# A change to a kernel

A Trainium2 kernel in raw Bass. Each change is traced through the code before it is run; then its result is given, and at the end why.

## The inputs

From the reference program:

~~~python
kernel_name = 'mk_recurrent_d1_jaxref_r4_51abd4'
~~~

The reference program's inputs, by name, type and shape:

~~~text
L0_attn_x: float32 [1, 2048, 512]
L0_attn_Wq: float32 [512, 2048]
L0_attn_bq: float32 [2048]
L0_attn_Wk: float32 [512, 512]
L0_attn_bk: float32 [512]
L0_attn_Wv: float32 [512, 512]
L0_attn_bv: float32 [512]
L0_attn_Wo: float32 [2048, 512]
L0_attn_bo: float32 [512]
L0_ffn_gate_w: float32 [32, 512]
L0_ffn_bias: float32 [32]
L0_ffn_w_gate: float32 [32, 256, 512]
L0_ffn_w_up: float32 [32, 256, 512]
L0_ffn_w_down: float32 [32, 512, 256]
L0_ffn_sg: float32 [256, 512]
L0_ffn_su: float32 [256, 512]
L0_ffn_sd: float32 [512, 256]
~~~

## The kernel

This version passes the check below. Parts that the changes do not touch are left out, as marked.

~~~python
from contextlib import ExitStack
import numpy as np
import concourse.bass as bass
from concourse import mybir
F32 = mybir.dt.float32
F32R = mybir.dt.float32r
BF16 = mybir.dt.bfloat16
U32 = mybir.dt.uint32
ACT = mybir.ActivationFunctionType
ALU = mybir.AluOpType
AX = mybir.AxisListType
P = 128
T, C = 2048, 512
HEADS, KV, HD = 16, 4, 128
G = HEADS // KV
E, K, CAP = 32, 6, 192
I = 256
NT, NC = T // P, C // P
TG, NG = 512, T // 512
# ... lines 20 to 26 left out
ROPED = HEADS + KV
UNITS = [4 * (r + 1) for r in range(NG)]
BEFORE = [sum(UNITS[:r]) for r in range(NG)]
HU = sum(UNITS)
# ... lines 31 to 52 left out
def project(nc, ins, d, keep, block):
    with ExitStack() as ctx:
        sb = lambda n, s, dt=F32: ctx.enter_context(nc.sbuf_tensor(n, s, dt, align_bytes=64))
        sem = keep["semaphore"]
# ... lines 57 to 63 left out
        t1, row_out = sb("t1", [P, NG, TG]), sb("row_out", [P, 4, C])
# ... lines 65 to 82 left out
        wk, dk = sb("wk", [P, K, NT]), sb("dk", [P, K, NT])
        wsum, wrec = sb("wsum", [P, NT]), sb("wrec", [P, NT])
        scat = sb("scat", [P, K, NT], U32)
# ... lines 86 to 93 left out
        held = sb("held", [P, K, NT])
# ... lines 95 to 108 left out
        row_stored = [sem(f"row_stored{k}") for k in range(4)]
# ... lines 110 to 112 left out
        zero_ready, table_cleared, scattered = sem("zero_ready"), sem("table_cleared"), sem("scattered")
# ... lines 114 to 120 left out
        down_psum, down_evicted = sem("down_psum"), sem("down_evicted")
# ... lines 122 to 130 left out
        xv = ins["x"].rearrange("(n p) c -> p n c", p=P)
        xnv = d["xn"].rearrange("(n p) c -> p n c", p=P)
        @block.sync
        def _(sp):
            sp.dma_start(xn[:, 0:2, :], xv[:, 0:2, :]).then_inc(x_half_loaded, 16)
            sp.dma_start(xn[:, 2:4, :], xv[:, 2:4, :]).then_inc(x_loaded[0], 16)
            sp.dma_start(cst[:, :], ins["cst"]).then_inc(const_loaded, 16)
            sp.dma_start(wv[:, :, :], ins["wv"]).then_inc(wv_loaded, 16)
            for q in range(1, NG):
                sp.dma_start(xn[:, 4 * q:4 * q + 4, :], xv[:, 4 * q:4 * q + 4, :]).then_inc(x_loaded[q], 16)
            sp.dma_start(rope[:, :, :], ins["rope"]).then_inc(rope_loaded, 16)
            for b in range(2):
                sp.dma_start(w_raw[:, b, :], ins["wqk"][b]).then_inc(w_loaded[b], 16)
# ... lines 144 to 147 left out
            sp.dma_start(d["slot_token"].rearrange("(p n) o -> p (n o)", p=P), zero_u[:, :]).then_inc(table_cleared, 16)
            for t in range(NT):
                sp.wait_ge(v_evicted, t + 1)
                sp.dma_start(d["v"][t * P:(t + 1) * P, :], row_out[:, t % 4, :]).then_inc(row_stored[t % 4], 16)
            sp.wait_ge(xn_stored, 16 * NG)
            sp.wait_ge(xt_psum, NT)
            sp.dma_start(sgu, ins["sgu"]).then_inc(shared_loaded, 16)
            sp.dma_start(sdn, ins["sdn"]).then_inc(shared_loaded, 16)
            for u in range(NG):
                sp.sem_inc(rot_stored[u], 16)
            def store(n):
                for u in range(NG):
                    sp.wait_ge(rot_ready, 4 * n + u + 1)
                    sp.dma_start(d["qk"][bass.ds(n, 1), :, u * TG:(u + 1) * TG], t1[:, u:u + 1, :])\
                      .then_inc(rot_stored[u], 16)
            with sp.Fori(0, PAIRS - 1) as i:
                for b in range(2):
                    store(2 * i + b)
                    sp.dma_start(w_raw[:, b:b + 1, :], ins["wqk"][bass.ds(2 * i + b + 2, 1)].rearrange("a p c -> p a c"))\
                      .then_inc(w_loaded[b], 16)
            store(ROPED - 2)
            store(ROPED - 1)
# ... lines 170 to 172 left out
        def _(pool):
# ... lines 174 to 192 left out
            for t in range(NT):
                for k in range(K):
                    pool.indirect_dma_start(
                        d["slot_token"], bass.IndirectOffsetOnAxis(ap=scat[:, k, t:t + 1], axis=0),
                        tok[:, t:t + 1], None, bounds_check=E * CAP - 1, oob_is_err=False).then_inc(scattered, 16)
# ... lines 198 to 216 left out
        def _(act):
            act.dma_start(gw[:, :, :], ins["gate_w"]).then_inc(gw_loaded, 16)
            act.dma_start(bv[:, :], ins["bv"].rearrange("a c -> (a c)").partition_broadcast(2)).then_inc(small_loaded, 16)
            act.dma_start(keep["bias_row"][:, :], ins["bo"].rearrange("a c -> (a c)").partition_broadcast(P)).then_inc(bias_loaded, 16)
            act.dma_start(ebias[:, :], ins["ebias"].partition_broadcast(P)).then_inc(small_loaded, 16)
            act.dma_start(tok[:, :], ins["tok"]).then_inc(tok_loaded, 16)
# ... lines 223 to 234 left out
            def value_rows(t):
                act.wait_ge(v_psum, t + 1)
                if t >= 4:
                    act.wait_ge(row_stored[t % 4], 16 * (t // 4))
# ... lines 239 to 269 left out
            with act.Fori(0, PAIRS - 1) as i:
# ... lines 271 to 283 left out
            for g in range(NG):
                if g + 1 < NG:
                    silu(g + 1)
                for r in range(4):
                    t = 4 * g + r
                    act.wait_ge(down_psum, t + 1)
                    act.wait_ge(row_stored[t % 4], 16 * (4 + t // 4))
                    nc.scalar.activation(row_out[:, t % 4, :], p_v[:, t % 2, :], ACT.Copy).then_inc(down_evicted, 1)
                    act.wait_ge(down_evicted, t + 1)
                    act.dma_start(d["shared"][t * P:(t + 1) * P, :], row_out[:, t % 4, :]).then_inc(row_stored[t % 4], 16)
        @block.vector
        def _(dve):
# ... lines 296 to 387 left out
            for k in range(K):
# ... lines 389 to 391 left out
            for k in range(2, K - 1):
                link(v.tensor_tensor(rc, rc, hot(k), ALU.add))
            link(v.tensor_tensor(sel_b[:, :, :], rc, hot(K - 1), ALU.add))
# ... lines 395 to 399 left out
            for k in range(K):
# ... lines 401 to 406 left out
            for k in range(K):
# ... lines 408 to 429 left out
            with dve.Fori(0, HEADS // 2) as i:
                head(2 * i, 0, QSCALE, True)
                head(2 * i + 1, 1, QSCALE, True)
            with dve.Fori(HEADS // 2, PAIRS - 1) as i:
# ... lines 434 to 449 left out
            for k in range(2, K):
# ... lines 451 to 454 left out
            for k in range(K):
# ... lines 456 to 458 left out
        def _(pe):
# ... lines 460 to 516 left out
            with pe.Fori(0, PAIRS) as i:
# ... lines 518 to 548 left out
    return {"turned": rot_ready, "row_stored": row_stored, "scattered": scattered, "xn_stored": xn_stored, "wv_ready": wv_ready,
            "shared_ready": shared_ready, "down_psum": down_psum, "down_evicted": down_evicted, "bias_loaded": bias_loaded}
def attention_parts(nc, keep):
    with ExitStack() as ctx:
        sb = lambda n, s, dt=F32: ctx.enter_context(nc.sbuf_tensor(n, s, dt, align_bytes=64))
        m = {"prob": sb("prob", [P, HU * TG])}
        m |= {n: sb(n, [P, PRING, TG], F32R) for n in ("pt_hi", "pt_lo")}
        m |= {n: sb(n, [P, 2, TG]) for n in ("inv_cols", "head_out")}
        m |= {"mask": sb("mask", [P, TG]), "chunk_min": sb("chunk_min", [P, NRING, 4]), "row_min": sb("row_min", [P, NRING]),
              "chunk_sum": sb("chunk_sum", [P, NG, 4, NG])}
        m |= {n: sb(n, [P, NG, 4]) for n in ("row_sum", "inv_sum")}
    return m
def attend(nc, ins, d, keep, block, early, parts, mlp):
    JU = G * HU
    SRING, TRING = 5, 2
    LAG = 2
# ... lines 565 to 568 left out
    OPENING = 8
    sem = keep["semaphore"]
    band = lambda k: keep["bands"][:, k, :]
    q_raw, k_raw = (keep["pair_raw"][:, b, :].rearrange("p (r n) -> p r n", r=NG) for b in range(2))
    v_raw = keep["rows_raw"][:, :].rearrange("p (n c) -> p n c", c=HD)
    token_rows = keep["rows_raw"][0:HALF, :].rearrange("p (b h c) -> p b h c", b=2, h=2)
    q_hi, k_hi = keep["left"][:, :], keep["right"][:, 0:T]
    q_lo, k_lo = band(2), band(3)
    v_hi, v_lo = (band(k).rearrange("p (n c) -> p n c", c=HD) for k in range(2))
    prob, pt_hi, pt_lo, inv_cols, head_out, mask, chunk_min, row_min, chunk_sum, row_sum, inv_sum = (
        parts[n] for n in ("prob", "pt_hi", "pt_lo", "inv_cols", "head_out", "mask", "chunk_min", "row_min", "chunk_sum", "row_sum",
                           "inv_sum"))
    cst = keep["cst"]
    ident, ones = cst[:, C_ID:C_ID + P], cst[:, C_ONES:C_ONES + P]
    p_s, p_t, p_o = keep["psum"][:, 0:5, :], keep["psum"][:, 5:7, :], keep["psum"][:, 7, :]
    mask_ready, diagonal_seen = sem("mask_ready"), sem("diagonal_seen")
    q_loaded = [sem(f"q_loaded{r}") for r in range(NG)]
    k_loaded = [sem(f"k_loaded{r}") for r in range(NG)]
    v_loaded = [sem(f"v_loaded{r}") for r in range(NG)]
    split_hi = sem("split_hi")
    q_split, k_split, v_split = sem("q_split"), sem("k_split"), sem("v_split")
    scores_ready, min_chain, min_ready, exp_done = sem("scores_ready"), sem("min_chain"), sem("min_ready"), sem("exp_done")
    bank_filled, pt_hi_ready, pt_ready = sem("bank_filled"), sem("pt_hi_ready"), sem("pt_ready")
    sum_chain, inv_ready, inv_stored = sem("sum_chain"), sem("inv_ready"), sem("inv_stored")
    cols_loaded = [sem(f"cols_loaded{b}") for b in range(2)]
    pv_done, out_ready = sem("pv_done"), sem("out_ready")
    index_loaded = sem("index_loaded")
    out_stored = [sem(f"out_stored{b}") for b in range(2)]
    SCORE_CREDIT, PV_CREDIT = HU, 16
    groups = [(g, r) for g in range(G) for r in range(NG)]
    def rows(g, r):
        return [(i, 16 * g + 4 * r + i, r + 1) for i in range(4)]
    def chunk_index(g, r, i, c):
        return HU * g + BEFORE[r] + i * (r + 1) + c
    def first_key(r, i, c):
        return TG * c - (TG // 2 if i == 0 and c == r > 0 else 0)
    def width(r, i, c):
        return (first_key(r, i, c + 1) if c < r else TG * r + P * (i + 1)) - first_key(r, i, c)
    def prob_at(r, i, key):
        return TG * (BEFORE[r] + i * (r + 1)) + key
    def unit_index(g, r, k):
        return HU * g + BEFORE[r] + k
    def first_row(r, k):
        return max(0, k - 4 * r)
    chunks = [(g, r, i, c) for g in range(G + 1) for r in range(NG) for i in range(4) for c in range(r + 1)]
    opening = [("chunk", *c) for c in chunks[:AHEAD - HOLD]]
    def turns(more):
        made = AHEAD - HOLD
        for u, (g, r, k) in enumerate((g, r, k) for g, r in groups for k in range(UNITS[r])):
            if k == LAG - 1 and (g, r) != groups[0]:
                yield "out", *groups[NG * g + r - 1], 0
            yield "unit", g, r, k
            if not more and u == JU - OPENING:
                yield ("experts",)
            want = u + 1 + AHEAD - HOLD + sum(u >= a for a in EXTRA)
            want = min(want, JU) if u + 1 + AHEAD - HOLD < JU else u + 1 + AHEAD - HOLD
            for c in chunks[made:want] if more or made < JU else []:
                yield "chunk", *c
            made = max(made, want)
        yield "out", *groups[-1], 0
    def late_chunks():
        return chunks[AHEAD - HOLD - EXP_LAG:AHEAD - HOLD]
    def for_each_head(engine, do):
        for j in range(KV):
            do(j, j < KV - 1)
    @block.sync
    def _(sp):
        def load(j, g, r):
            if g == 0:
                sp.wait_ge(k_split, 4 * j + r + 1)
                sp.dma_start(k_raw[:, r:r + 1, :], d["qk"][bass.ds(HEADS + j, 1), :, r * TG:(r + 1) * TG]
                             .rearrange("a p n -> p a n")).then_inc(k_loaded[r], 16)
            sp.wait_ge(q_split, 16 * j + 4 * g + r + 1)
            sp.dma_start(q_raw[:, r:r + 1, :], d["qk"][bass.ds(G * j + g, 1), :, r * TG:(r + 1) * TG]
                         .rearrange("a p n -> p a n")).then_inc(q_loaded[r], 16)
            if g == 0:
                sp.wait_ge(v_split, 4 * j + r + 1)
                sp.dma_start(v_raw[:, 4 * r:4 * r + 4, :],
                             d["v"].rearrange("(n p) c -> p n c", p=P)[:, 4 * r:4 * r + 4, bass.ds(j * HD, HD)])\
                  .then_inc(v_loaded[r], 16)
# ... lines 649 to 668 stand in the diff
            blocks = lambda m: m.rearrange("p (a b) -> p a b", b=P) if len(m.shape) == 2 else m
            nc.gpsimd.tensor_tensor(blocks(hi), blocks(raw), ones.unsqueeze(1).to_broadcast([P, TG // P, P]),
                                    ALU.mult).then_inc(split_hi, 1)
            pool.wait_ge(split_hi, count)
            nc.gpsimd.tensor_tensor(lo, raw, hi.bitcast(F32), ALU.subtract).then_inc(done, 1)
        for s in (q_split, k_split, v_split):
            pool.sem_inc(s, 4)
        pool.sem_inc(scores_ready, SCORE_CREDIT)
        pool.sem_inc(pv_done, PV_CREDIT)
        pool.sem_inc(exp_done, SRING)
        pool.sem_inc(pt_ready, TRING)
        pool.sem_inc(out_ready, 2)
        pool.sem_inc(inv_stored, 16 * NG)
        for b in range(2):
            pool.sem_inc(out_stored[b], 16)
        for name in ("x_psum", "gu_ready", "gu_done", "y_done", "in_ready", "dn_ready"):
            pool.sem_inc(mlp[name], 2)
        for b in range(2):
            pool.sem_inc(mlp["stored"][b], 16)
        pool.sem_inc(mlp["y_evicted"], 1)
        pool.wait_ge(early["turned"], 4 * ROPED)
        pool.wait_ge(early["shared_ready"], NC + 1)
        with pool.Fori(0, KV) as j:
            at = [0]
            def nth():
                at[0] += 1
                return 24 * j + at[0]
            def queries(g, r):
                cols = slice(r * TG, (r + 1) * TG)
                pool.wait_ge(q_loaded[r], 64 * j + 16 * g + 16)
                pool.wait_ge(scores_ready, JU * j + HU * g - HU + BEFORE[r] + UNITS[r] + SCORE_CREDIT)
                split(q_hi[:, cols], q_lo[:, cols], q_raw[:, r, :], q_split, nth())
            def keys(r):
                cols = slice(r * TG, (r + 1) * TG)
                pool.wait_ge(k_loaded[r], 16 * j + 16)
                pool.wait_ge(scores_ready, JU * j + SCORE_CREDIT)
                split(k_hi[:, cols], k_lo[:, cols], k_raw[:, r, :], k_split, nth())
            def values(r):
                pool.wait_ge(v_loaded[r], 16 * j + 16)
                pool.wait_ge(pv_done, JU * j - UNITS[NG - 1] + 4 * r + 4 + PV_CREDIT)
                split(v_hi[:, 4 * r:4 * r + 4, :], v_lo[:, 4 * r:4 * r + 4, :],
                      v_raw[:, 4 * r:4 * r + 4, :], v_split, nth())
            queries(0, 0)
            keys(0)
            queries(0, 1)
            keys(1)
            for r in range(2, NG):
                keys(r)
                queries(0, r)
            for g, r in groups[NG:]:
                queries(g, r)
                if g == 1:
                    values(r)
        pool.wait_ge(v_split, 4 * KV + 4)
        pool.wait_ge(index_loaded, 16)
        pool.wait_ge(early["xn_stored"], 16 * NG)
        for e in range(2):
            for h in range(2):
                pool.indirect_dma_start(token_rows[:, e, h, :], None, d["xn"],
                                        bass.IndirectOffsetOnAxis(ap=keep["index"][:, 2 * e + h:2 * e + h + 1], axis=0),
                                        bounds_check=T - 1, oob_is_err=False).then_inc(mlp["gathered"][e], 16)
        pool.wait_ge(scores_ready, JU * KV + SCORE_CREDIT)
        for e in range(2):
            whole = lambda m: m.rearrange("p c (u v) -> p (c u) v", v=P)
            pool.wait_ge(mlp["gu_loaded"][e], 16)
            nc.gpsimd.tensor_tensor(whole(mlp["gu_hi"][e]), whole(mlp["gu_raw"][:, e, :, :]),
                                    ones.unsqueeze(1).to_broadcast([P, NC * 2 * I // P, P]), ALU.mult).then_inc(split_hi, 1)
            pool.wait_ge(split_hi, 24 * KV + e + 1)
            nc.gpsimd.tensor_tensor(mlp["gu_lo"][e], mlp["gu_raw"][:, e, :, :], mlp["gu_hi"][e].bitcast(F32),
                                    ALU.subtract).then_inc(mlp["first_gu"], 1)
    @block.scalar
    def _(act):
        def head(j, more, begin=False):
            late = [] if begin else late_chunks()
            def exp(g, r, i, c):
                row, m, w = 16 * g + 4 * r + i, chunk_index(g, r, i, c), width(r, i, c)
                if c == 0:
                    act.wait_ge(min_ready, 64 * j + row + 1)
                at = prob_at(r, i, first_key(r, i, c))
                nc.scalar.activation(prob[:, at:at + w], p_s[:, m % SRING, 0:w], ACT.Exp,
                                     bias=row_min[:, row % NRING:row % NRING + 1], scale=-1.0,
                                     accum_out=chunk_sum[:, r, i, c:c + 1]).then_inc(exp_done, 1)
            def chunk(g, r, i, c):
                late.append((g, r, i, c))
# ... lines 753 to 791 stand in the diff
        for_each_head(act, head)
    @block.vector
    def _(dve):
        v = nc.vector
        dve.wait_ge(early["down_psum"], NT)
        v.memset(mask[:, 0:TG - P], 0.0).then_inc(mask_ready, 1)
        v.tensor_copy(mask[:, TG - P:TG], cst[:, C_MASK:C_MASK + P]).then_inc(mask_ready, 1)
        dve.wait_ge(mask_ready, 2)
        def head(j, more, begin=False):
            def chunk(g, r, i, c):
                m, row = chunk_index(g, r, i, c), 16 * g + 4 * r + i
                dve.wait_ge(scores_ready, JU * j + m + 1 + SCORE_CREDIT)
                s = p_s[:, m % SRING, 0:width(r, i, c)]
                least = row_min[:, row % NRING:row % NRING + 1]
                part = chunk_min[:, row % NRING, c:c + 1]
                if c < r:
                    v.tensor_reduce(part, s, AX.X, ALU.min).then_inc(min_chain, 1)
                    return
                masked = lambda into, floor: v.tensor_tensor_reduce(s, s, mask[:, TG - width(r, i, c):TG], 1.0, floor,
                                                                    ALU.add, ALU.min, into)
                if r == 0:
                    dve.sem_inc(diagonal_seen, 1)
                    masked(least, 3e38).then_inc(min_ready, 1)
                    return
                made = (HU - 2 * UNITS[0]) * (4 * j + g) + sum(4 * n + (n > 1) * 4 for n in range(1, r)) + i * (r + (r > 1))
                dve.wait_ge(min_chain, made + r)
                dve.sem_inc(diagonal_seen, 1)
                if r == 1:
                    masked(least, chunk_min[:, row % NRING, 0:1]).then_inc(min_ready, 1)
                    return
                masked(part, 3e38).then_inc(min_chain, 1)
                dve.wait_ge(min_chain, made + r + 1)
                v.tensor_reduce(least, chunk_min[:, row % NRING, 0:r + 1], AX.X, ALU.min).then_inc(min_ready, 1)
            def unit(g, r, k):
                m, x = unit_index(g, r, k), P * first_row(r, k)
                if k == 0:
                    inverse(g, r)
                dve.wait_ge(pt_hi_ready, JU * j + m + 1)
                v.tensor_tensor(pt_lo[:, m % PRING, x:TG], p_t[:, m % TRING, x:TG],
                                pt_hi[:, m % PRING, x:TG].bitcast(F32), ALU.subtract).then_inc(pt_ready, 1)
            def inverse(g, r):
                n = 4 * g + r
                dve.wait_ge(exp_done, JU * j + BEFORE[r] + HU * g + UNITS[r] + SRING)
                v.tensor_reduce(row_sum[:, r, :], chunk_sum[:, r, :, 0:r + 1], AX.X, ALU.add).then_inc(sum_chain, 1)
                dve.wait_ge(sum_chain, 16 * j + n + 1)
                dve.wait_ge(inv_stored, 16 * (16 * j + n + 1))
                v.reciprocal(inv_sum[:, r, :], row_sum[:, r, :]).then_inc(inv_ready, 1)
            def out(g, r, _):
                n = 4 * g + r
                dve.wait_ge(cols_loaded[n % 2], 16 * (8 * j + n // 2 + 1))
                dve.wait_ge(pv_done, JU * j + unit_index(g, r, UNITS[r] - 1) + 1 + PV_CREDIT)
                dve.wait_ge(out_stored[n % 2], 16 * (8 * j + n // 2) + 16)
                v.tensor_tensor(head_out[:, n % 2, :].rearrange("p (i q) -> p i q", i=4), p_o.rearrange("p (i q) -> p i q", i=4),
                                inv_cols[:, n % 2, :].rearrange("p (q i) -> p i q", i=4), ALU.mult).then_inc(out_ready, 1)
            do = {"chunk": chunk, "unit": unit, "out": out, "experts": lambda: mlp["rest_of_tokens"](dve, 0, 0)}
            for what, *at in opening if begin else turns(more):
                do[what](*at)
        head(0, True, begin=True)
        for_each_head(dve, head)
    @block.tensor
    def _(pe):
        def head(j, more, begin=False):
            waiting = []
            def chunk(g, r, i, c):
                m, w = chunk_index(g, r, i, c), width(r, i, c)
                if i == 0 and c == 0:
                    pe.wait_ge(q_split, 16 * j + 4 * g + r + 1 + 4)
                    if g % G == 0:
                        pe.wait_ge(k_split, 4 * j + g + r + 1 + 4)
                pe.wait_ge(exp_done, JU * j + m + 1)
                a, keys = slice((4 * r + i) * P, (4 * r + i + 1) * P), slice(first_key(r, i, c), first_key(r, i, c) + w)
                out = p_s[:, m % SRING, 0:w]
                nc.tensor.matmul(out, q_hi[:, a], k_hi[:, keys], start=True, stop=False)
                nc.tensor.matmul(out, q_hi[:, a], k_lo[:, keys], start=False, stop=False)
                nc.tensor.matmul(out, q_lo[:, a], k_hi[:, keys], start=False, stop=True).then_inc(scores_ready, 1)
            def multiply(g, r, k):
                m, x = unit_index(g, r, k), P * first_row(r, k)
                if g == 0 and k % 4 == 0 and k // 4 == r:
                    pe.wait_ge(v_split, 4 * j + r + 1 + 4)
                if k == 0:
                    pe.wait_ge(out_ready, 16 * j + 4 * g + r + 2)
                pe.wait_ge(pt_ready, JU * j + m + 1 + TRING)
                last = three_passes(nc, p_o[:, x:TG], v_hi[:, k, :], v_lo[:, k, :],
                                    pt_hi[:, m % PRING, x:TG], pt_lo[:, m % PRING, x:TG], k == 0, k == UNITS[r] - 1)
                last.then_inc(pv_done, 1)
            def unit(g, r, k):
                m = unit_index(g, r, k)
                pe.wait_ge(pt_ready, JU * j + m + 1)
                for i in range(first_row(r, k), 4):
                    if k == 0:
                        pe.wait_ge(exp_done, JU * j + chunk_index(g, r, i, r) + 1 + SRING)
                    at = prob_at(r, i, k * P)
                    last = nc.tensor.transpose(p_t[:, m % TRING, i * P:(i + 1) * P], prob[:, at:at + P], ident)
                last.then_inc(bank_filled, 1)
                waiting.append((g, r, k))
                if len(waiting) > LAG:
                    multiply(*waiting.pop(0))
            def first_tokens():
                pe.wait_ge(exp_done, JU * KV + SRING)
                mlp["turn_tokens"](pe, 0, 0)
            do = {"chunk": chunk, "unit": unit, "out": lambda *_: None, "experts": first_tokens}
            for what, *at in opening if begin else turns(more):
# ... lines 894 to 896 left out
        head(0, True, begin=True)
        pe.wait_ge(early["down_evicted"], NT)
        for_each_head(pe, head)
    return {"bank_filled": (bank_filled, JU * KV), "pv_done": (pv_done, JU * KV + PV_CREDIT), "out_ready": (out_ready, 16 * KV + 2),
            "out_stored": [(s, 16 + 16 * KV * len(groups) // 2) for s in out_stored]}
# ... lines 902 to 904 left out
def expert_parts(nc, keep):
    sem = keep["semaphore"]
    both = lambda n: [sem(f"{n}{b}") for b in range(2)]
    band = lambda k: keep["bands"][:, k, :]
    m = {"index": keep["index"], "rows": keep["rows_raw"][0:HALF, :].rearrange("p (b h c) -> p b h c", b=2, h=2),
         "gu_raw": keep["pair_raw"][:, :, :].rearrange("p b (c n) -> p b c n", c=NC)}
# ... lines 911 to 914 left out
    with ExitStack() as ctx:
        sb = lambda n, s, dt=F32: ctx.enter_context(nc.sbuf_tensor(n, s, dt, align_bytes=64))
        m |= {"dn_raw": sb("dn_raw", [P, 2, NI, C]), "et": sb("et", [P, 2, NC, 2, CAP], F32R), "sums": sb("sums", [P, 2, 2, NI * CAP]),
# ... lines 918 to 924 left out
    m |= {n: both(n) for n in ("gathered", "gu_loaded", "dn_loaded", "stored")}
# ... lines 926 to 950 left out
def experts(nc, ins, d, keep, block, early, attention, mlp, mix):
    index, rows, gu_raw, gu_hi, gu_lo, dn_raw, dn_hi, dn_lo, et, sums, low, silu, inner, in_hi, in_lo = (
        mlp[n] for n in ("index", "rows", "gu_raw", "gu_hi", "gu_lo", "dn_raw", "dn_hi", "dn_lo", "et", "sums", "low", "silu", "inner",
                         "in_hi", "in_lo"))
    rows_out, wo_raw, wo_hi, wo_lo, p_x, p_gu, p_y = (mlp[n] for n in ("rows_out", "wo_raw", "wo_hi", "wo_lo", "p_x", "p_gu", "p_y"))
    gathered, gu_loaded, dn_loaded, stored = (mlp[n] for n in ("gathered", "gu_loaded", "dn_loaded", "stored"))
    wo_loaded, wo_hi_ready, wo_ready, gu_hi_ready, gu_ready, dn_hi_ready, dn_ready = (
        mlp[n] for n in ("wo_loaded", "wo_hi_ready", "wo_ready", "gu_hi_ready", "gu_ready", "dn_hi_ready", "dn_ready"))
    x_psum, et_ready, gu_done, low_copied, gate_summed, up_summed = (
        mlp[n] for n in ("x_psum", "et_ready", "gu_done", "low_copied", "gate_summed", "up_summed"))
    silu_ready, inner_ready, in_hi_ready, in_ready, y_done, y_evicted = (
        mlp[n] for n in ("esilu_ready", "inner_ready", "in_hi_ready", "in_ready", "y_done", "y_evicted"))
# ... lines 963 to 965 left out
    def _(sp):
        def load(e, b):
            sp.wait_ge(gu_ready, e - 1)
            sp.dma_start(gu_raw[:, b, :, :], ins["wgu"][bass.ds(e, 1)].rearrange("e p c n -> p (e c) n")).then_inc(gu_loaded[b], 16)
        sp.wait_ge(*attention["bank_filled"])
        sp.dma_start(wo_raw[:, :, :], ins["wo"][:, HEADS - 1:HEADS, :]).then_inc(wo_loaded, 16)
        for b in range(2):
            sp.wait_ge(mlp["first_gu"], b + 1)
            load(2 + b, b)
        sp.wait_ge(wo_ready, 1)
        sp.dma_start(wo_raw[:, :, :], ins["wo"][:, 0:1, :]).then_inc(wo_loaded, 16)
        with sp.Fori(1, E // 2 - 1) as i:
            for b in range(2):
                load(2 * i + b + 2, b)
            sp.wait_ge(wo_ready, i + 1)
            sp.dma_start(wo_raw[:, :, :], ins["wo"][:, bass.ds(i, 1), :]).then_inc(wo_loaded, 16)
        for k in range(4):
            sp.wait_ge(early["row_stored"][k], 16 * 8)
        for b in range(2):
            sp.wait_ge(*attention["out_stored"][b])
# ... lines 986 to 989 left out
        for b in range(2):
            sp.dma_start(mix["shared"][:, b, :], d["shared"][b * P:(b + 1) * P, :]).then_inc(mix["shared_loaded"][b], 16)
            sp.dma_start(mix["x"][:, b, :], ins["x"][b * P:(b + 1) * P, :]).then_inc(mix["x_loaded"][b], 16)
    @block.gpsimd
    def _(pool):
        pool.sem_inc(mix["s_done"], CR)
        for e in range(E):
            b = e % 2
            if e + 2 < E:
                pool.wait_ge(x_psum, e + 1 + CR)
                for h in range(2):
                    at = 2 * (e + 2) + h
                    pool.indirect_dma_start(rows[:, b, h, :], None, d["xn"],
                                            bass.IndirectOffsetOnAxis(ap=index[:, at:at + 1], axis=0),
                                            bounds_check=T - 1, oob_is_err=False).then_inc(gathered[b], 16)
            pool.wait_ge(dn_hi_ready, e + 1)
            nc.gpsimd.tensor_tensor(dn_lo[:, b, :, :], dn_raw[:, b, :, :], dn_hi[:, b, :, :].bitcast(F32),
                                    ALU.subtract).then_inc(dn_ready, 1)
            if e == 0:
                for b in range(2):
                    pool.wait_ge(*attention["out_stored"][b])
# ... lines 1011 to 1016 left out
    def _(act):
        def weights(e, b):
            act.wait_ge(gu_loaded[b], 8 * (e - b) + 16)
            act.wait_ge(gu_done, e + 1)
            nc.scalar.activation(gu_hi[b], gu_raw[:, b, :, :], ACT.Copy).then_inc(gu_hi_ready, 1)
# ... lines 1022 to 1032 left out
        def store(e, b):
            act.wait_ge(y_evicted, e + 1 + 1)
            act.dma_start(d["expert"].rearrange("(e p h) c -> e p h c", h=2, p=HALF)[bass.ds(e, 1)]
                          .rearrange("e p h c -> p (e h) c"), rows_out[:, b, :, :]).then_inc(stored[b], 16)
        def down_weights(e, b):
            act.wait_ge(dn_loaded[b], 8 * (e - b) + 16)
            act.wait_ge(y_done, e + 1)
            nc.scalar.activation(dn_hi[:, b, :, :], dn_raw[:, b, :, :], ACT.Copy).then_inc(dn_hi_ready, 1)
        def load_down(e, b):
            act.wait_ge(dn_ready, e + 1)
            act.dma_start(dn_raw[:, b, :, :], ins["wdn"][bass.ds(e, 1)].rearrange("e p c n -> p (e c) n")).then_inc(dn_loaded[b], 16)
        def project_weights(h, count):
            act.wait_ge(wo_loaded, 16 * count)
            nc.scalar.activation(wo_hi[:, bass.ds(h, 1), :], wo_raw[:, :, :], ACT.Copy).then_inc(wo_hi_ready, 1)
        def step(e, b, weights_ahead, tokens_ahead):
            lows(e, b)
            if tokens_ahead:
                mlp["round_tokens"](act, e + 1, 1 - b)
# ... lines 1051 to 1054 left out
            store(e - 1, 1 - b)
# ... lines 1056 to 1062 left out
        mlp["round_tokens"](act, 1, 1)
# ... lines 1064 to 1068 left out
        with act.Fori(0, PAIRS) as i:
# ... lines 1070 to 1079 left out
        store(E - 2, 0)
        mix["round_heads"](act, 1, 1)
        evict(E - 1, 1)
        store(E - 1, 1)
    @block.vector
    def _(dve):
        v = nc.vector
        def weights(e, b):
            dve.wait_ge(gu_hi_ready, e - 1)
            v.tensor_tensor(gu_lo[b], gu_raw[:, b, :, :], gu_hi[b].bitcast(F32), ALU.subtract).then_inc(gu_ready, 1)
# ... lines 1090 to 1104 left out
        def step(e, b, weights_ahead, tokens_ahead):
            add(e, b)
            if tokens_ahead:
                mlp["rest_of_tokens"](dve, e + 1, 1 - b)
# ... lines 1109 to 1112 left out
        with dve.Fori(0, PAIRS) as i:
# ... lines 1114 to 1119 left out
    def _(pe):
# ... lines 1121 to 1142 left out
        def step(e, b, tokens_ahead):
            gate_up(e, b)
            if tokens_ahead:
                mlp["turn_tokens"](pe, e + 1, 1 - b)
            down(e - 1, 1 - b)
        pe.wait_ge(mlp["first_gu"], 1)
        gate_up(0, 0)
        mlp["turn_tokens"](pe, 1, 1)
        pe.wait_ge(*attention["out_ready"])
        pe.wait_ge(mlp["first_gu"], 2)
        with pe.Fori(0, PAIRS) as i:
# ... lines 1154 to 1159 left out
def mix_parts(nc, keep):
    sem = keep["semaphore"]
# ... lines 1162 to 1167 left out
    with ExitStack() as ctx:
        sb = lambda n, s, dt=F32: ctx.enter_context(nc.sbuf_tensor(n, s, dt, align_bytes=64))
        m["chosen"] = sb("chosen", [P, 2, K, C])
# ... lines 1171 to 1180 left out
def combine(nc, ins, d, keep, out, block, early, mlp, m):
# ... lines 1182 to 1189 left out
    wo_hi, wo_lo = mlp["wo_hi"], mlp["wo_lo"]
# ... lines 1191 to 1194 left out
    def _(sp):
        def load_heads(t, b):
            sp.wait_ge(o_ready, t + 1)
            sp.dma_start(o_raw[:, b, :, :], d["o"][bass.ds(t, 1)].rearrange("a p h n -> p (a h) n")).then_inc(o_loaded[b], 16)
        def load_shared(t, b):
            sp.wait_ge(mix_chain, K * (t - 2) + 1)
            sp.dma_start(shared[:, b, :], d["shared"][bass.ds(t * P, P), :]).then_inc(shared_loaded[b], 16)
        def load_x(t, b):
            sp.wait_ge(result_ready, t - 1 + BANKS)
            sp.dma_start(x[:, b, :], ins["x"][bass.ds(t * P, P), :]).then_inc(x_loaded[b], 16)
        def store(t, b):
            sp.wait_ge(result_ready, t + 1 + BANKS)
            sp.dma_start(out[bass.ds(t * P, P), :], result[:, b, :]).then_inc(written[b], 16)
        def step(t, b, heads_ahead):
# ... lines 1209 to 1211 left out
            store(t, b)
# ... lines 1213 to 1215 left out
        with sp.Fori(0, NT // 2 - 2) as i:
# ... lines 1217 to 1220 left out
        for b in range(2):
            store(NT - 2 + b, b)
# ... lines 1223 to 1225 left out
    def _(pool):
        pool.sem_inc(turned, 1)
        pool.wait_ge(cleared, 2)
        for b in range(2):
            pool.wait_ge(mlp["stored"][b], 16 * (E // 2) + 16)
        with pool.Fori(0, NT // 2) as i:
            for b in range(2):
                pool.wait_ge(slot_ready, 2 * i + b + 1)
                turn(nc, tick, keep["cst"], turned, 2 * i + b)
                for k in range(K):
                    pool.indirect_dma_start(chosen[:, b, k, :], None, d["expert"],
                                            bass.IndirectOffsetOnAxis(ap=slot[:, b, k:k + 1], axis=0),
                                            bounds_check=E * CAP - 1, oob_is_err=False).then_inc(chosen_loaded[b], 16)
    @block.scalar
    def _(act):
        def gates(t, b):
            act.wait_ge(mix_chain, K * t + K)
            nc.scalar.activation(gate[:, b, :], mixed[:, b, :], ACT.Silu).then_inc(gate_ready, 1)
        with act.Fori(0, NT // 2 - 1) as i:
# ... lines 1245 to 1250 left out
    def _(dve):
# ... lines 1252 to 1255 left out
        def blend(t, b):
            dve.wait_ge(shared_loaded[b], 8 * (t - b) + 16)
            dve.wait_ge(chosen_loaded[b], 8 * K * (t - b) + 16 * K)
            dve.wait_ge(weight_ready, t + 1)
            for k in range(K):
                if k:
                    dve.wait_ge(mix_chain, K * t + k)
                v.scalar_tensor_tensor(mixed[:, b, :], chosen[:, b, k, :], weight[:, b, k:k + 1],
                                       mixed[:, b, :] if k else shared[:, b, :], ALU.mult, ALU.add).then_inc(mix_chain, 1)
        def next_slots(t, b):
            if not (isinstance(t, int) and t < 2):
                dve.wait_ge(mix_chain, K * (t - 1))
            v.tensor_copy(weight[:, b, :], keep["weight"][:, :, bass.ds(t, 1)].rearrange("p k t -> p (k t)")).then_inc(weight_ready, 1)
            v.tensor_copy(slot[:, b, :], keep["slot"][:, :, bass.ds(t, 1)].rearrange("p k t -> p (k t)")).then_inc(slot_ready, 1)
# ... lines 1270 to 1286 left out
        dve.wait_ge(early["bias_loaded"], 16)
# ... lines 1288 to 1292 left out
        dve.wait_ge(mlp["dn_ready"], E + CR)
# ... lines 1294 to 1297 left out
        with dve.Fori(0, NT // BANKS - 1) as i:
# ... lines 1299 to 1303 left out
    def _(pe):
        with pe.Fori(0, NT // BANKS) as i:
# ... lines 1306 to 1313 left out
def build(nc, ins, out):
    d = {
        "xn": nc.dram_tensor("xn_rows", (T, C), F32).ap(),
        "qk": nc.dram_tensor("qk_heads", (ROPED, P, T), F32).ap(),
        "v": nc.dram_tensor("v_rows", (T, KV * HD), F32).ap(),
        "o": nc.dram_tensor("o_heads", (NT, P, HEADS, P), F32).ap(),
        "inv": nc.dram_tensor("inverse_sums", (KV * G * NG, TG), F32).ap(),
        "slot_token": nc.dram_tensor("slot_token", (E * CAP, 1), U32).ap(),
        "expert": nc.dram_tensor("expert_rows", (E * CAP, C), F32).ap(),
        "shared": nc.dram_tensor("shared_rows", (T, C), F32).ap(),
    }
    with ExitStack() as ctx:
        sb = lambda n, s, dt=F32: ctx.enter_context(nc.sbuf_tensor(n, s, dt, align_bytes=64))
        keep = {"cst": sb("cst", [P, C_END]), "slot": sb("slot", [P, K, NT], U32), "weight": sb("weight", [P, K, NT]),
                "slot_now": sb("slot_now", [P, 2, K], U32), "weight_now": sb("weight_now", [P, 2, K]), "tick": sb("tick", [1, 1]),
                "index": sb("index", [HALF, 2 * E], U32)}
# ... lines 1330 to 1332 left out
                 "semaphore": lambda n: ctx.enter_context(nc.semaphore(n))}
        block = ctx.enter_context(nc.Block())
        early = project(nc, ins, d, keep, block)
        nc.disable_value_cache = True
        keep |= {"bands": sb("bands", [P, 4, T], F32R), "left": sb("left", [P, T], F32R), "right": sb("right", [P, T + 2], F32R)}
        parts, mlp, mix = attention_parts(nc, keep), expert_parts(nc, keep), mix_parts(nc, keep)
        attention = attend(nc, ins, d, keep, block, early, parts, mlp)
        experts(nc, ins, d, keep, block, early, attention, mlp, mix)
        combine(nc, ins, d, keep, out, block, early, mlp, mix)
def lay_out(L0_attn_x, L0_attn_Wq, L0_attn_bq, L0_attn_Wk, L0_attn_bk, L0_attn_Wv, L0_attn_bv, L0_attn_Wo,
# ... lines 1343 to 1346 left out
    wq = np.asarray(L0_attn_Wq).reshape(C, G, KV, HD).transpose(2, 1, 0, 3).reshape(HEADS, C, HD)
    wk = np.asarray(L0_attn_Wk).reshape(C, KV, HD).transpose(1, 0, 2)
    w = np.concatenate([wq, wk])[:, :, split]
    bq = np.asarray(L0_attn_bq).reshape(G, KV, HD).transpose(1, 0, 2).reshape(HEADS, HD)
    b = np.concatenate([bq, np.asarray(L0_attn_bk).reshape(KV, HD)])[:, split]
# ... lines 1352 to 1357 left out
    return {
# ... lines 1359 to 1366 left out
        "wgu": a(np.concatenate([rows(L0_ffn_w_gate), rows(L0_ffn_w_up)], axis=3)),
        "wdn": a(rows(L0_ffn_w_down)),
# ... lines 1369 to 1374 left out
def kernel(**inputs):
# ... lines 1376 to 1379 left out
    ins = {n: nc.dram_tensor(f"in_{n}", v.shape, mybir.dt.from_np(v.dtype), kind="ExternalInput").ap()
           for n, v in arrays.items()}
    out = nc.dram_tensor("out", (T, C), F32, kind="ExternalOutput").ap()
    build(nc, ins, out)
    r = run_bass_kernel_spmd(nc, [{f"in_{n}": v for n, v in arrays.items()}], core_ids=[0])
    return r.results[0]["out"].reshape(1, T, C)
~~~

## The check

Each version is built for the chip and then run in the instruction-level simulator with its race detector on. The run must end, and the outputs must be finite and agree with the reference within bounds. A version can fail by a data race, a semaphore race, a deadlock, NaN or inf, wrong values, a read of memory that it has not written, or a refusal by the build. The simulator fills memory that was never written with NaN and refuses most reads of bytes that still belong to an earlier tile.

## Change 1, to the kernel above

~~~diff
--- before.py
+++ after.py
@@ -649,20 +649,43 @@
         sp.wait_ge(early["wv_ready"], 2)
         for k in range(4):
             sp.wait_ge(early["row_stored"][k], 16 * 4)
-        with sp.Fori(0, KV) as j:
-            for r in range(NG):
-                load(j, 0, r)
-            for g, r in groups[NG:]:
-                load(j, g, r)
-        sp.wait_ge(early["scattered"], 16 * NT * K)
-        sp.dma_start(keep["index"].rearrange("p (e h) -> p e h", h=2), d["slot_token"].rearrange("(e p h) o -> p e (h o)", e=E, h=2)).then_inc(index_loaded, 16)
-        sp.wait_ge(q_split, 16 * KV + 4)
-        sp.wait_ge(k_split, 4 * KV + 4)
-        for e in range(2):
-            sp.dma_start(mlp["gu_raw"][:, e, :, :], ins["wgu"][e]).then_inc(mlp["gu_loaded"][e], 16)
-        sp.wait_ge(bank_filled, JU * KV - HU + UNITS[0])
-        for e in range(2):
-            sp.dma_start(mlp["dn_raw"][:, e, :, :], ins["wdn"][e]).then_inc(mlp["dn_loaded"][e], 16)
+        def spread_sums(n):
+            sp.wait_ge(inv_ready, n + 1)
+            sp.dma_start(d["inv"][n:n + 1, :].rearrange("a (p i) -> p (a i)", i=4), inv_sum[:, n % NG, :]).then_inc(inv_stored, 16)
+        def fetch_sums(n):
+            sp.wait_ge(inv_stored, 16 * (n + 1 + NG))
+            sp.wait_ge(out_ready, n + 1)
+            sp.dma_start(inv_cols[:, n % 2, :], d["inv"][n:n + 1, :].rearrange("a n -> (a n)").partition_broadcast(P))\
+              .then_inc(cols_loaded[n % 2], 16)
+        def store(n):
+            j, (g, r) = n // 16, groups[n % 16]
+            sp.wait_ge(out_ready, n + 1 + 2)
+            sp.dma_start(d["o"][4 * r:4 * r + 4, :, KV * g + j:KV * g + j + 1, :].rearrange("i p a q -> p i (a q)"),
+                         head_out[:, n % 2, :].rearrange("p (i q) -> p i q", i=4)).then_inc(out_stored[n % 2], 16)
+        STRIPS, LEAD = 16 * KV, 6
+        for n in range(LEAD):
+            load(n // 16, *groups[n % 16])
+        for k in range(4):
+            sp.wait_ge(early["row_stored"][k], 16 * 8)
+        for n in range(STRIPS):
+            spread_sums(n)
+            fetch_sums(n)
+            if n + LEAD < STRIPS:
+                load((n + LEAD) // 16, *groups[(n + LEAD) % 16])
+            if n:
+                store(n - 1)
+            if n == STRIPS - NG - 1:
+                sp.wait_ge(early["scattered"], 16 * NT * K)
+                sp.dma_start(keep["index"].rearrange("p (e h) -> p e h", h=2), d["slot_token"].rearrange("(e p h) o -> p e (h o)", e=E, h=2)).then_inc(index_loaded, 16)
+                sp.wait_ge(q_split, 16 * KV + 4)
+                sp.wait_ge(k_split, 4 * KV + 4)
+                for e in range(2):
+                    sp.dma_start(mlp["gu_raw"][:, e, :, :], ins["wgu"][e]).then_inc(mlp["gu_loaded"][e], 16)
+            if n == STRIPS - NG:
+                sp.wait_ge(bank_filled, JU * KV - HU + UNITS[0])
+                for e in range(2):
+                    sp.dma_start(mlp["dn_raw"][:, e, :, :], ins["wdn"][e]).then_inc(mlp["dn_loaded"][e], 16)
+        store(STRIPS - 1)
     @block.gpsimd
     def _(pool):
         def split(hi, lo, raw, done, count):
@@ -753,39 +776,16 @@
                 if len(late) > EXP_LAG:
                     exp(*late.pop(0))
             def unit(g, r, k):
-                m, x, n = unit_index(g, r, k), P * first_row(r, k), NG * g + r
+                m, x = unit_index(g, r, k), P * first_row(r, k)
                 act.wait_ge(bank_filled, JU * j + m + 1)
                 act.wait_ge(pv_done, JU * j + m - PRING + 1 + PV_CREDIT)
                 nc.scalar.activation(pt_hi[:, m % PRING, x:TG], p_t[:, m % TRING, x:TG], ACT.Copy)\
                   .then_inc(pt_hi_ready, 1)
                 if late and m + AHEAD >= JU and not (more and m + AHEAD - HOLD >= JU):
                     exp(*late.pop(0))
-                if k == 1:
-                    spread_sums(n)
-                if k == LAG and n:
-                    store(n - 1)
-                if k == min(4, UNITS[r] - 1):
-                    fetch_sums(n)
-            def spread_sums(n):
-                g, r = groups[n]
-                act.wait_ge(inv_ready, 16 * j + n + 1)
-                nc.scalar.dma_start(d["inv"][bass.ds(16 * j + n, 1), :].rearrange("a (p i) -> p (a i)", i=4),
-                                    inv_sum[:, r, :]).then_inc(inv_stored, 16)
-            def fetch_sums(n):
-                act.wait_ge(inv_stored, 16 * (16 * j + n + 1 + NG))
-                act.wait_ge(out_ready, 16 * j + n + 1)
-                nc.scalar.dma_start(inv_cols[:, n % 2, :], d["inv"][bass.ds(16 * j + n, 1), :]
-                                    .rearrange("a n -> (a n)").partition_broadcast(P)).then_inc(cols_loaded[n % 2], 16)
-            def store(n):
-                g, r = groups[n]
-                act.wait_ge(out_ready, 16 * j + n + 1 + 2)
-                nc.scalar.dma_start(d["o"][4 * r:4 * r + 4, :, bass.ds(KV * g + j, 1), :].rearrange("i p a q -> p i (a q)"),
-                                    head_out[:, n % 2, :].rearrange("p (i q) -> p i q", i=4)).then_inc(out_stored[n % 2], 16)
             do = {"chunk": chunk, "unit": unit, "out": lambda *_: None, "experts": lambda: mlp["round_tokens"](act, 0, 0)}
             for what, *at in opening if begin else turns(more):
                 do[what](*at)
-            if not begin:
-                store(len(groups) - 1)
         head(0, True, begin=True)
         for k in range(4):
             act.wait_ge(early["row_stored"][k], 16 * 8)
~~~

### Trace

1. The diff, in order.
- SP: `Fori(0, KV)` around `load` becomes an unrolled loop of 64 strips. Six loads come first (`LEAD`), then waits for `row_stored` at 16*8. Each trip issues spread, fetch, load n+6 and store n-1. It touches `inv`, `inv_sum`, `inv_cols`, `head_out`, `o`, `inv_stored`, `cols_loaded` and `out_stored`.
- SP: the index, `gu_raw` and `dn_raw` loads move inside at n=59 and n=60.
- Act: spread, fetch and store leave `unit`, taking with them the waits on `inv_ready`, `inv_stored` and `out_ready`. The last `store` of each head goes too.

2. Operands. `inv_sum[:, n % NG, :]` needs r = n%4. With n = 16j+4g+r this holds: n=59 gives j=3, g=2, r=3. `KV * g + j` is the old head index, and `d["inv"][n:n+1]` is the old row. `load` receives integers; `bass.ds` already takes an integer in `store(ROPED - 2)`. SP is a hardware descriptor queue like Act, and these are plain copies between DRAM and SBUF. Legal.

3. Does the fixed order spread, fetch, load, store lock up?
- n=0: spread waits `inv_ready` 1. Fetch waits `inv_stored` 80 (credit 64 plus its own 16) and `out_ready` 1, met by the credit of 2. Load 6 waits `q_split` 7, less credit 4, so strip 2 split.
- n=1: spread needs inverse(1), in DVE's unit(1,0), which precedes out(0) because out is yielded at k == LAG-1 = 1 of the next strip. Fetch(1) waits `out_ready` 2, the credit. Store(0) waits 3, so out(0), whose columns came from fetch(0).
- n=2: fetch waits 3, so out(0). Store(1) waits 4, so out(1), which needs `out_stored[1]` 16, the credit.
- n=30: inverse(30) waits `inv_stored` 496, so 27 spreads, through 26. Fetch(30) needs out(28), proved by store(28) at n=29. Out(29) needs store(27), issued at n=28.
- n=63: fetch(63) needs out(61). After the loop store(63) waits 66, so out(63), which needs store(61), issued at n=62. The cycle is open everywhere.

4. Can inverse(n) need a strip that SP has not loaded? Loads through n+5 are issued before spread(n). Scores run `AHEAD - HOLD` chunks plus extras ahead, and those constants are left out. The `prob` ring holds 40 chunks, one g of four strips. For r=3, chunk i=0, c=2 has offset 2 and is read until unit 11, so its exponent cannot run more than about 31 chunks ahead safely. The score lead exceeds that by the exponent lag, which the five score slots confine. The lead is therefore below 40, and no strip past n+3 is needed. Six strips suffice.

5. Can a load block SP for a split that itself needs SP?
- Load 20 (j=1, g=1, r=0), after fetch(14), waits strip 16 split. Pool's first query of that head needs scores of strip 12, which inverse(14) proves.
- Load 21, after fetch(15), waits strip 17, behind `keys(0)`, which needs all 160 scores of head 0. Inverse(15) proves them, and load 16 supplied the keys.
- Load 22 waits strip 18, behind `keys(1)` and `keys(2)`, supplied by loads 17 and 18.
- Load 25 waits strip 21, behind `values(0)`, needing real `pv_done` 160-12 = 148. Fetch(19) has already seen out(17).
- The `v_split` wait for load 16 is real count 1, made in strip 4's part of head 0. No cycle.

6. The moved tail. At n=59 all loads were issued by n=57. `q_split` 68 needs queries(3,3), hence scores of strip 59, proved by inverse(59). `gu_raw` lies on `pair_raw`, free once both split waits pass. At n=60 `bank_filled` 640-40+4 = 604 needs unit (60, k=3). Multiply(60,0), issued on the way, needs `out_ready` 62, so out(59), which store(59) just saw. DVE's next need of columns from SP is out(60), already fed by fetch(60). Pool's gather needs `index_loaded`, sent at n=59, while the tokens are used at unit 152, in strip 63. Reached.

7. Does the SP write to `inv_cols` touch memory still used by `project`? Its tensors were released. SP waits `row_stored` at 16*8 before any spread. That covers Act's last row stores, and `inv_ready` comes from DVE after `down_psum` NT. Closed by those waits.

8. Act loses `inv_ready`. Does an exponent then overwrite `chunk_sum[:, r, i, c]` before inverse(g, r) reads it? The exponent of (g+1, r) waits `min_ready` for its row. On DVE that minimum belongs to a chunk 40 after the strip's first. With a lead under 40 it is queued after unit(g, r, 0). Inverse waits `sum_chain` for its own reduce before going on, so the read has completed. The Trainium skill states that the Vector queue is strict FIFO. Ordered.

9. Act also loses `out_ready`, which put it after DVE's final out. What may Act write early? `down_weights` needs only `dn_loaded` and the `y_done` credit; `dn_hi`'s place is left out. The return still offers `pv_done`, yet no printed line takes it, so its waiter is unprinted. Evictions follow PE's `down`, which comes after PE's `out_ready` wait. The final `head_out` read was asynchronous before, and SP and Pool still wait for `out_stored`. No printed line shows an unordered write.

10. Shared counts. Each spread is followed by a wait for its full `inv_stored` total before the next, so two never mix. The Trainium skill says that only the full 16 means all data landed; fetch waits for it before reading `inv` back. Per-parity `out_stored` and `cols_loaded` stay serialised through out(n).

11. Weighing. No cycle, stale read or wrong index appears. The riskiest new access is the exponent's `chunk_sum` write without `inv_ready`, closed by `act.wait_ge(min_ready, 64 * j + row + 1)` behind the inverse on DVE. What remains is the lost `out_ready` at Act's entry to the experts, where the layout is unprinted. The forecast is a pass.

Verdict before the run: it passes the check (chance of passing: 75 in 100).

### Result

The version passed the check. It also gave the right result on a Trainium2 chip.

## Why change 1 passed

A near version failed with a data race:

~~~text
RaceCondition: Single-core race (core 0)
WRITE(inv_cols) without proper synchronization with prior op READ(row_out) that updates row_stored0 to 128, but this WRITE only waited on row_stored0 >= 112. Both are SDMA packets (numbered per (queue, engine) ring, over the whole run, in the order their producers registered them): prior is packets on HWDGE queue of Activation (qActDynamicHW) engines 0,1,2,3,4,5,6,7,8,9,10,11,12,13,14,15 (#17 on engine 0); current is packets on HWDGE queue of SP (qSPDynamicHW) engines 0,1,2,3,4,5,6,7,8,9,10,11,12,13,14,15 (#146 on engine 0): different DMA queues, and nothing but a waited semaphore orders packe [cut]
[cut]
~~~

From that version to this one:

~~~diff
--- before.py
+++ after.py
@@ -666,4 +666,6 @@
         for n in range(LEAD):
             load(n // 16, *groups[n % 16])
+        for k in range(4):
+            sp.wait_ge(early["row_stored"][k], 16 * 8)
         for n in range(STRIPS):
             spread_sums(n)
~~~

The easiest place to break was the first SP write into `inv_cols`. Act's last stores in `project`, `act.dma_start(d["shared"]...row_out[:, t % 4, :])`, read `row_out`, and the message shows that `inv_cols` reuses bytes of it. Those stores are Act DMAs; the fetch is now an SP DMA. `row_stored[k]` gets four increments of 16 from the `d["v"]` stores and four from the `d["shared"]` stores, 128 in all. The kept line is `sp.wait_ge(early["row_stored"][k], 16 * 8)`, standing before `spread_sums(0)`.

The near version lacks exactly those two lines. Its message says that `WRITE(inv_cols)` waited only on `row_stored0 >= 112` while the `READ(row_out)` raises it to 128. The 112 is one store short: Act waits `16 * (4 + t // 4)`, which is 112 at t=12, before it evicts into `row_out`, and that reaches SP through other semaphores.

Before the change, the fetch was issued by Act after Act's own `row_stored` wait at `16 * 8`, which still stands after `head(0, True, begin=True)`. Moving the DMA to SP left that wait behind. The rule is in the message, "nothing but a waited semaphore orders" the packets, and in the Trainium skill's DMA page, which gives completion semaphores as the only ordering.

The trace in hindsight. Step 7 decided it: "SP waits `row_stored` at 16*8 before any spread. That covers Act's last row stores". The final weighing nevertheless called the `chunk_sum` write the riskiest access.

Step 4 is false in "c=2 has offset 2 and is read until unit 11": for i=0, c=2 < r, `first_key(3, 0, 3)` is 1536-256 = 1280, so that chunk ends at key 1280 and is last read at unit 9. Its lead bound also rests on left-out constants, `AHEAD`, `HOLD` and `EXTRA`.

Step 8 leans on that lead; step 9 on an unprinted layout. Step 8's "a chunk 40 after the strip's first" is exact only for r=0, i=0: the minimum of row i comes with chunk c=r, which is 40 + i*(r+1) + r after, so 40 is the least distance and the conclusion keeps. The result shows no race or deadlock there in the simulator; the chip run shows a correct result, not ordering on every schedule.

To carry over. When a DMA moves to another engine's queue, list the waits that its old engine had already passed, and check that the new engine waits for the last reader of any reused bytes before its first write.
